# A change to a kernel

A Trainium2 kernel in Tile. Each change is traced through the code before it is run; then its result is given, and at the end why.

## The inputs

From the reference program:

~~~python
kernel_name = 'mk_gnn_resnorm_d1_gnn_r8_99b27d'
_drawn_inputs = setup_inputs
def setup_inputs(seed: int=0):
    np.random.seed(seed)
    _w = jnp.asarray
    def _rec_inputs():
        import jax
        import jax.numpy as jnp
        _gk = jax.random.key(seed)
        x = -0.0003713 + 1 * jax.random.normal(jax.random.fold_in(_gk, 1), (6250, 128), jnp.float32)
        _s = jax.random.randint(jax.random.fold_in(_gk, 2), (100000,), 0, 6250, jnp.int32)
        _d = jax.random.randint(jax.random.fold_in(_gk, 3), (100000,), 0, 6250, jnp.int32)
        _loop = jnp.arange(6250, dtype=jnp.int32)
        src = jnp.concatenate([_s, _d, _loop])
        dst = jnp.concatenate([_d, _s, _loop])
        _o = jnp.argsort(dst, stable=True)
        src = src[_o]
        dst = dst[_o]
        edge_attr_128 = 5.93493e-05 + 1.00006 * jax.random.normal(jax.random.fold_in(_gk, 11), (206250, 128), jnp.float32)
        return (x, src, dst, edge_attr_128)
    x, src, dst, edge_attr_128 = _rec_inputs()
    def _L0_gnn_setup():
        import jax, jax.numpy as jnp
        import numpy as np
        N_NODES = 12500
        N_EDGES = 75000
        HIDDEN = 128
        key = jax.random.key(seed)
        ks = jax.random.split(key, 12)
        s = 0.05
        x = jax.random.normal(ks[0], (N_NODES, HIDDEN), dtype=jnp.float32)
        edge_index = jax.random.randint(ks[1], (2, N_EDGES), 0, N_NODES, dtype=jnp.int64)
        edge_features = jax.random.normal(ks[2], (N_EDGES, HIDDEN), dtype=jnp.float32)
        global_feat = jax.random.normal(ks[3], (1, HIDDEN), dtype=jnp.float32)
        W_c = jax.random.normal(ks[4], (3 * HIDDEN, HIDDEN), dtype=jnp.float32) * s
        b_c = jnp.zeros((HIDDEN,), dtype=jnp.float32)
        W1 = jax.random.normal(ks[5], (HIDDEN, HIDDEN), dtype=jnp.float32) * s
        b1 = jnp.zeros((HIDDEN,), dtype=jnp.float32)
        W2 = jax.random.normal(ks[6], (HIDDEN, HIDDEN), dtype=jnp.float32) * s
        b2 = jnp.zeros((HIDDEN,), dtype=jnp.float32)
        W3 = jax.random.normal(ks[7], (HIDDEN, HIDDEN), dtype=jnp.float32) * s
        b3 = jnp.zeros((HIDDEN,), dtype=jnp.float32)
        return {'x': x, 'edge_index': edge_index, 'edge_features': edge_features, 'global_feat': global_feat, 'W_c': W_c, 'b_c': b_c, 'W1': W1, 'b1': b1, 'W2': W2, 'b2': b2, 'W3': W3, 'b3': b3}
    _L0_gnn_all = _L0_gnn_setup()
    _L0_gnn_in = {k: v for k, v in _L0_gnn_all.items() if k in ('global_feat', 'W_c', 'b_c', 'W1', 'b1', 'W2', 'b2', 'W3', 'b3')}
    del _L0_gnn_all
    return {'x': x, 'src': src, 'dst': dst, 'edge_attr_128': edge_attr_128, 'L0_gnn_global_feat': _L0_gnn_in['global_feat'], 'L0_gnn_W_c': _L0_gnn_in['W_c'], 'L0_gnn_b_c': _L0_gnn_in['b_c'], 'L0_gnn_W1': _L0_gnn_in['W1'], 'L0_gnn_b1': _L0_gnn_in['b1'], 'L0_gnn_W2': _L0_gnn_in['W2'], 'L0_gnn_b2': _L0_gnn_in['b2'], 'L0_gnn_W3': _L0_gnn_in['W3'], 'L0_gnn_b3': _L0_gnn_in['b3']}
def setup_inputs(seed=0):
    import zlib
    import numpy as np
    out = dict(_drawn_inputs(seed))
    spreads = {'L0_gnn_b_c': (0.0, 0.8),
     'L0_gnn_b1': (0.0, 0.8),
     'L0_gnn_b2': (0.0, 0.303),
     'L0_gnn_b3': (0.0, 0.1)}
    factors = {}
    for name, (base, spread) in spreads.items():
        noise = np.random.default_rng([zlib.crc32(name.encode()), seed]).standard_normal(out[name].shape)
        drawn = base * np.exp(spread * noise) if base else spread * noise
        out[name] = jnp.asarray(drawn.astype(out[name].dtype))
    for name, factor in factors.items():
        out[name] = (out[name] * factor).astype(out[name].dtype)
    return out
~~~

## The kernel

This version passes the check below. Parts that the changes do not touch are left out, as marked.

~~~python
from contextlib import ExitStack
import concourse.bass as bass
import concourse.tile as tile
from concourse import mybir
from concourse._compat import with_exitstack
F32 = mybir.dt.float32
BF16 = mybir.dt.bfloat16
I32 = mybir.dt.int32
I16 = mybir.dt.int16
U8 = mybir.dt.uint8
AF = mybir.ActivationFunctionType
ALU = mybir.AluOpType
DVE = mybir.EngineType.DVE
PSUM = bass.MemoryType.PSUM
P = 128
BL = 209
# ... lines 17 to 20 left out
LOAD_COLS = 6
PN = 102
STEP = 16
QUAD = 4
PAIRS = LOAD_COLS // 2
THREE = 3
# ... lines 27 to 29 left out
SOONER = 6
LOAD_CHUNKS = 6
PLACES = 2
FILL = 4
ROW = 136
SETS = 6
FILL_BUCKETS = 5
LATE_BUFS = 8
JOINED = 5
HALF = 4
EACH = 3
COPIES = EACH
EARLY = ()
SCATTER, ADDED = 1.3, 1.87
LOADED, CODED, COMPARED, GATHERED, SETTLED = 34.0, 21.0, 17.5, 14.0, 10.5
NAMED, EQUALLED, SUMMED, READY, NUMBERED = 20.0, 17.5, 14.0, 10.5, 7.5
FIRST = 24.0
LEAD = 0
SHARE = 2
PREP, SUM, FILLED = 0.85, 0.97, 0.6
# ... lines 50 to 55 stand in the diff
BANKS = 3
TABLES = 6
LANES = 12
SYNC = mybir.DependencyInfo(mybir.DependencyClass.Sync, mybir.DependencyReason.DATA)
NO_SYNC = mybir.DependencyInfo(mybir.DependencyClass.NoSync, mybir.DependencyReason.SCHED_ONLY)
@with_exitstack
def kernel_body(
    ctx: ExitStack,
    tc: tile.TileContext,
    x: bass.AP,
    src: bass.AP,
    edge_attr: bass.AP,
    global_feat: bass.AP,
    w_c: bass.AP,
    b_c: bass.AP,
    w1: bass.AP,
    b1: bass.AP,
    w2: bass.AP,
    b2: bass.AP,
    w3: bass.AP,
    b3: bass.AP,
    out: bass.AP,
):
    nc = tc.nc
    N, D = x.shape
    E = edge_attr.shape[0]
    assert D == P and E >= P
    NB = -(-N // BL)
    TB = sum(g[1] for g in GROUPS)
    NC = 2 * TB
    KB = QUAD * (NB + 1)
    assert E >= PN * NC and all(2 * g[1] % QUAD == 0 for g in GROUPS)
    assert NB * STEP <= 500 and KB <= P
    E0 = PN * NC
    T, R = divmod(E - E0, P)
    TC = T + (R > 0)
    W = D + 1
    groups = []
    s0 = c0 = 0
    for n, (size, pairs, chunks, end) in enumerate(GROUPS):
        s1 = s0 + pairs
        c1 = min(TC, c0 + size)
        groups.append((c0, c1, chunks, end, s0, s1))
# ... lines 99 to 101 left out
    rows_of = [((NB - 1) * chunks + end) * P for _, _, chunks, end, _, _ in groups]
    assert all(r <= 1 << 16 for r in rows_of)
    B_MAX = max(g[5] - g[4] for g in groups)
    Q_MAX = 2 * B_MAX // QUAD
    assert Q_MAX <= 128
    const = ctx.enter_context(tc.tile_pool(name="const", bufs=1))
# ... lines 108 to 111 left out
    ones_h = const.tile([P, P], BF16, name="ones_h")
# ... lines 113 to 115 left out
    weight_i = const.tile([P, 1], I32, name="weight_i")
# ... lines 117 to 119 left out
    sums_t = const.tile([P, NB * BL], F32, name="sums_t")
    most_of = const.tile([KB, 3 * G], F32, name="most_of")
    many_i = const.tile([1, 1], I32, name="many_i")
# ... lines 123 to 147 left out
    def rows_dma(out, in_):
        for _ in range(2):
            if put["todo"]:
                put["todo"].pop(0)()
# ... lines 152 to 154 left out
    def node_rows_of(pool, n0, n, bufs=2, load=None):
# ... lines 156 to 163 left out
    rows_p = ctx.enter_context(tc.tile_pool(name="rows", bufs=ROWS))
    sets_p = ctx.enter_context(tc.tile_pool(name="sets", bufs=1))
    with ExitStack() as phase:
        sort_p = phase.enter_context(tc.tile_pool(name="sort", bufs=5))
        pairs_in = phase.enter_context(tc.tile_pool(name="pairs_in", bufs=2))
        per = phase.enter_context(tc.tile_pool(name="per", bufs=2))
        keep = phase.enter_context(tc.tile_pool(name="keep", bufs=1))
        chunks_p = phase.enter_context(tc.tile_pool(name="chunks", bufs=8))
        own_p = phase.enter_context(tc.tile_pool(name="own", bufs=4))
        hots = phase.enter_context(tc.tile_pool(name="hots", bufs=4))
        ps = phase.enter_context(tc.tile_pool(name="ps", bufs=1, space=PSUM))
        both_ps = ps.tile([P, 4 * P], F32, name="both_ps")
        iota_ps, slot_ps, twice_ps = (both_ps[:, a:a + w] for a, w in (
            (0, BL), (2 * P, P), (3 * P, P)))
        def shared():
            nc.gpsimd.iota(iota_f, pattern=[[1, BL + 1]], base=0, channel_multiplier=0,
                           allow_small_or_imprecise_dtypes=True)
            nc.gpsimd.iota(part_f, pattern=[[0, 1]], base=0, channel_multiplier=1,
# ... lines 182 to 184 left out
            v.memset(ones_h, 1.0)
            v.memset(most_of, 0.0)
            v.memset(zero_c, 0.0)
            v.tensor_scalar(weight_i, part_f, 63.0, None, op0=ALU.add)
# ... lines 189 to 194 left out
        src_i = keep.tile([P, TC], I32, name="src_i")
# ... lines 196 to 201 left out
        pair_i = keep.tile([PN, NC], I32, name="pair_i")
        pair_block = keep.tile([PN, NC], BF16, name="pair_block")
        pair_low = pair_i.bitcast(F32)
        by_slot = keep.tile([P, P], F32, name="by_slot")
        rank_h = keep.tile([PN, PN], BF16, name="rank_h")
        unit_h = keep.tile([KB, KB], BF16, name="unit_h")
        lower_h = keep.tile([KB, KB], BF16, name="lower_h")
# ... lines 209 to 212 left out
        quad_of = keep.tile([KB, 2, QUAD], F32, name="quad_of")
        twice = keep.tile([P, P], F32, name="twice")
        half_p = keep.tile([P, 1], F32, name="half_p")
        def code_of(g):
            return float(BL * (G - 1 - g) + 1)
        def scratch(name):
            return per.tile([P, STEP * (NB + 1)], F32, name=name, bufs=1)
# ... lines 220 to 229 left out
        def own_nodes(c0, c1):
            part, node, wrap = whole_nodes(src_i[:, c0:c1], c1 - c0)
            part_i = wrap.bitcast(I32)
            nc.vector.tensor_scalar(part_i, part, 1, None, op0=ALU.add)
            low_i = node.bitcast(I32)
# ... lines 235 to 239 left out
        def node_codes(g):
            _, _, _, _, s0, s1 = groups[g]
            if s1 > s0:
                a, b = 2 * s0, 2 * s1
                part, node, wrap = whole_nodes(pair_i[:, a:b], b - a)
                quot_i = wrap.bitcast(I32)
                block = pair_block[:, a:b]
                over = scratch("third")[:PN, :b - a]
                nc.vector.tensor_scalar(quot_i, part, 1.0 / BL, 0.5 / BL - 0.5, op0=ALU.mult,
                                        op1=ALU.add)
                nc.vector.scalar_tensor_tensor(node, quot_i, -float(BL), part,
                                               op0=ALU.mult, op1=ALU.add)
# ... lines 252 to 254 left out
                nc.vector.scalar_tensor_tensor(node, block, float(BL), node,
                                               op0=ALU.mult, op1=ALU.add)
                nc.vector.tensor_sub(block, quot_i, block)
                nc.vector.tensor_scalar(pair_low[:, a:b], node, code_of(g), None, op0=ALU.add)
# ... lines 259 to 262 left out
        def fill_rows(g):
# ... lines 264 to 272 left out
            def some(b0, b1):
# ... lines 274 to 283 left out
                rows = places[place][b0 * room * P:b1 * room * P, :].rearrange(
                    "(b r) c -> b r c", b=b1 - b0)[:, room * P - tail:, :]
                sync_dma(rows.rearrange("b (p k) c -> p b (k c)", k=k),
                         fill[:, :k * ROW].unsqueeze(1).to_broadcast([P, b1 - b0, k * ROW]))
            def last():
                k = end_tail // P
                r1 = (NB - 1) * room * P + end_room * P
                sync_dma(places[place][r1 - end_tail:r1, :].rearrange("(p k) c -> p (k c)", k=k),
                         fill[:, :k * ROW])
            return [lambda b=b: some(b, min(NB - 1, b + FILL_BUCKETS))
                    for b in range(first, NB - 1, FILL_BUCKETS)] + [last]
        slot_of, pair_of = {}, {}
        slots_done, pairs_done = set(), set()
        def positions(g):
            _, _, room, end_room, s0, s1 = groups[g]
            steps = []
            sets = range(0, 2 * (s1 - s0), STEP)
            quads = 2 * (s1 - s0) // QUAD
            def size(t):
                return min(STEP, 2 * (s1 - s0) - t)
            def per_set(t):
                return size(t) // QUAD
            got = {}
            own = {}
            def opened():
                if sets:
                    slot_of[g] = per.tile([P, 2 * B_MAX], F32, name="slot", bufs=3)
                    pair_of[g] = per.tile([P, B_MAX], I32, name="pair", bufs=3)
                    own["evens"] = per.tile([KB, Q_MAX], BF16, name="evens", bufs=2)
                    own["starts"] = per.tile([KB, Q_MAX], F32, name="starts", bufs=2)
                    own["earlier"] = per.tile([KB, Q_MAX], F32, name="earlier", bufs=1)
            steps.append(opened)
            in_set, small_of = {}, {}
            def whole(t):
# ... lines 318 to 354 stand in the diff
                    part_f[:KB],
# ... lines 356 to 361 stand in the diff
                for q in range(per_set(t)):
                    nc.tensor.matmul(
                        pr[:, q * QUAD * NB:(q + 1) * QUAD * NB], ones_h[:KB, :PN],
                        spread[:, q].rearrange("k (t b) -> k t b", b=NB + 1)[:, :, :NB],
                        start=False, stop=(q == per_set(t) - 1))
            def slot_set(t):
                nc.vector.tensor_reduce(
                    slot_of[g][:PN, t:t + size(t)],
                    small_of.pop(t)[:PN, :size(t) * NB].rearrange("p (t b) -> p t b", b=NB),
                    axis=mybir.AxisListType.X, op=ALU.max)
                slots_done.update((g, t + c) for c in range(size(t)))
            def all_sets():
                small = whole(ps.tile([P, 4, P], F32, name="small", bufs=2))
                small_of["all"] = small
                nc.tensor.matmul(small[:KB, :quads], same_h, own["evens"][:, :quads],
                                 start=True, stop=True)
                nc.tensor.matmul(small[:KB, 128:128 + quads], earlier_h, own["evens"][:, :quads],
                                 start=True, stop=True)
            def all_sets2():
                small = small_of["all"]
                total = per.tile([KB, Q_MAX], F32, name="total", bufs=1)
                base = per.tile([KB, 1], F32, name="base")
                here = own["earlier"][:, :quads]
                nc.vector.tensor_tensor_scan(total[:, :quads], ones[:KB, :quads],
                                             small[:KB, :quads], 0.0, op0=ALU.mult, op1=ALU.add)
                nc.vector.tensor_sub(here, total[:, :quads], small[:KB, :quads])
                nc.vector.tensor_add(here, here, small_of.pop("all")[:KB, 128:128 + quads])
                less = per.tile([KB, 1], F32, name="less")
                full = per.tile([KB, Q_MAX], F32, name="full", bufs=1)[:, :quads]
                nc.vector.tensor_scalar(less, bucket_of[:, 2:3], float((room - end_room) * P), None,
                                        op0=ALU.mult)
                nc.vector.scalar_tensor_tensor(full, here, less, own["evens"][:, :quads],
                                               op0=ALU.add, op1=ALU.add)
                nc.vector.tensor_scalar(full, full, float(room * P) + 0.5, FAR,
                                        op0=ALU.is_gt, op1=ALU.mult)
                nc.vector.scalar_tensor_tensor(
                    base, bucket_of[:, 0:1], float(room * P), bucket_of[:, 1:2],
                    op0=ALU.mult, op1=ALU.add)
                nc.vector.scalar_tensor_tensor(
                    here, here, base, own["starts"][:, :quads], op0=ALU.add, op1=ALU.subtract)
                nc.vector.tensor_max(here, here, full)
                own["total"] = total
            def goals():
                goal = whole(ps.tile([P, 4, P], F32, name="small", bufs=2))
                small_of["goals"] = goal
                nc.tensor.matmul(goal[:KB, 128:128 + quads], minus, own["earlier"][:, :quads],
                                 start=True, stop=True)
            def all_sets3():
                last = own["total"][:, quads - 1:quads]
                much = per.tile([KB, 1], F32, name="much")
                nc.vector.scalar_tensor_tensor(
                    much, bucket_of[:, 2:3], float((room - end_room) * P), last,
                    op0=ALU.mult, op1=ALU.add)
                nc.vector.tensor_scalar(most_of[:, 3 * g:3 * g + 1], much, float(room * P) + 0.5,
                                        None, op0=ALU.is_gt)
                nc.vector.tensor_reduce(much, own["starts"][:, :quads],
# ... lines 418 to 420 left out
                if g < len(TAILS):
                    tail, end_tail = tails_of(g)
                    least, end_least = room * P - tail, end_room * P - end_tail
                    nc.vector.scalar_tensor_tensor(
                        much, bucket_of[:, 2:3], float(least - end_least), last,
                        op0=ALU.mult, op1=ALU.add)
                    nc.vector.tensor_add(much, much, bucket_of[:, 1:2])
                    nc.vector.tensor_scalar(most_of[:, 3 * g + 2:3 * g + 3], much,
                                            float(least) - 0.5, None, op0=ALU.is_lt)
            def goals3():
                by = small_of.pop("goals")[:KB, 128:128 + quads]
                half_i = per.tile([KB, 3, Q_MAX], I32, name="half_i", bufs=1)
                jump = per.tile([KB, Q_MAX, 2, QUAD], BF16, name="jump")
                nc.vector.tensor_scalar(half_i[:, 0, :quads], by, 0.5, None, op0=ALU.mult)
                nc.vector.tensor_scalar(half_i[:, 1, :quads], half_i[:, 0, :quads], 8, None,
                                        op0=ALU.arith_shift_right)
                nc.vector.tensor_scalar(half_i[:, 2, :quads], half_i[:, 0, :quads], 255, None,
                                        op0=ALU.bitwise_and)
                for h in range(2):
                    nc.vector.tensor_tensor(
                        jump[:, :quads, h],
                        quad_of[:, h].unsqueeze(1).to_broadcast([KB, quads, QUAD]),
                        half_i[:, 1 + h, :quads].unsqueeze(2).to_broadcast([KB, quads, QUAD]),
                        op=ALU.mult)
# ... lines 445 to 451 stand in the diff
                    own["starts"][:, q0:q0 + per_set(t)].unsqueeze(2).to_broadcast([KB, per_set(t), P]),
# ... lines 453 to 482 stand in the diff
            at_step(end + 1 + 2 * APART, (0, goals))
# ... lines 484 to 491 stand in the diff
            return steps
        def reduce_steps(g):
            _, _, room, end_room, _, _ = groups[g]
            src_rows = places[place_of[g]]
            loads = []
            for b in range(NB):
                count = room if b < NB - 1 else end_room
                parts = -(-count // LOAD_CHUNKS)
                cuts = [count * k // parts for k in range(parts + 1)]
                loads += [(b, lo, hi, hi == count) for lo, hi in zip(cuts, cuts[1:])]
            halves = []
            for i, (b, lo, hi, last) in enumerate(loads):
                n = -(-(hi - lo) // HALF)
                cuts = [(hi - lo) * k // n for k in range(n + 1)]
                halves += [(i, a, e) for a, e in zip(cuts, cuts[1:])]
            chunks, hots_of, parts_of = {}, {}, {}
            def load(i):
                b, lo, hi, _ = loads[i]
                t = chunks_p.tile([P, LOAD_CHUNKS, ROW], F32, name="chunks")
                chunks[i] = t
# ... lines 512 to 526 left out
            def product(n):
                i, a, e = halves[n]
                b, lo, hi, last = loads[i]
                t, hot = chunks[i], hots_of.pop(n)
                if b % 2 == 0 and lo + a == 0:
                    while len(pending) > SUMS - 1:
                        add()
                    parts_of[b // 2] = ps.tile([P, 2, BL], F32, name="part", bufs=SUMS)
# ... lines 535 to 538 left out
                if e == hi - lo:
                    del chunks[i]
                    if last and (b % 2 == 1 or b == NB - 1):
                        pending.append((b // 2, n))
            def add():
                k, _ = pending.pop(0)
                part = parts_of.pop(k)
                here = sums_t[:, 2 * k * BL:min(NB, 2 * k + 2) * BL]
# ... lines 547 to 559 left out
            for n in range(len(halves)):
                def one(n=n):
# ... lines 562 to 567 left out
                    if pending and n >= pending[0][1] + BEHIND:
                        add()
                steps.append(one)
            def end():
                while pending:
                    add()
            steps.append(end)
            return steps
        def node_rows():
            steps = []
            def flat():
                return ps.tile([P, 4, P], F32, name="small", bufs=2)
            def combine():
                turn = per.tile([P, 2, D], F32, name="turn", bufs=1)
                small = flat()
                nc.tensor.matmul(small[:, 0, :1], wc_sb[:, 2, :], cols[:, 3:4],
                                 start=True, stop=True)
                nc.vector.tensor_add(c_bias, small[:, 0, :1], cols[:, 0:1])
                small = flat()
                for k in range(2):
                    nc.tensor.transpose(small[:, k, :], wc_sb[:, k, :], ident)
                nc.vector.tensor_copy(turn, small[:, :2, :])
                small = flat()
                for k in range(2):
                    nc.tensor.matmul(small[:, k, :], turn[:, k, :], w_sb["w1"],
                                     start=True, stop=True)
                nc.vector.tensor_copy(fold, small[:, :2, :])
            def biases():
                small = flat()
                nc.tensor.matmul(small[:, 0, :1], w_sb["w1"], c_bias, start=True, stop=True)
                nc.vector.tensor_add(z_bias, small[:, 0, :1], cols[:, 1:2])
                nc.vector.tensor_scalar(neg_b2, cols[:, 2:3], -1.0, None, op0=ALU.mult)
                b2_all = per.tile([P, P], F32, name="b2_all", bufs=1)
                nc.vector.tensor_scalar(b2_all, ones, cols[:, 2:3], None, op0=ALU.mult)
                small = flat()
                nc.tensor.matmul(small[:, 0, :], ones[:1, :], b3_row, start=True, stop=False)
                nc.tensor.matmul(small[:, 0, :], b2_all, w_sb["w3"], start=False, stop=True)
                nc.vector.tensor_copy(b3_all, small[:, 0, :])
# ... lines 606 to 609 left out
            def fetch(b0):
                n0, n1 = span(b0)
                of[b0] = node_rows_of(per, n0, n1 - n0)
            def turn(b0):
                turned = flat()
                x_sb = of.pop(b0)
# ... lines 616 to 619 left out
            def turn2(b0):
                n0, n1 = span(b0)
                x_t = per.tile([P, 4 * P], F32, name="x_t", bufs=1)
                nc.vector.tensor_copy(x_t[:, :n1 - n0], of.pop(("turn", b0)).rearrange(
                    "p b n -> p (b n)")[:, :n1 - n0])
                of["x", b0] = x_t
            def first(b0):
                n0, n1 = span(b0)
                z_ps = flat().rearrange("p b n -> p (b n)")
                nc.tensor.matmul(z_ps[:, :n1 - n0], fold[:, 0, :], of.pop(("x", b0))[:, :n1 - n0],
                                 start=True, stop=True)
                of["z", b0] = z_ps
            def first2(b0):
                n0, n1 = span(b0)
                z_sb = per.tile([P, 4 * P], F32, name="z_sb", bufs=1)
                nc.vector.tensor_scalar(z_sb[:, :n1 - n0], of.pop(("z", b0))[:, :n1 - n0], z_bias,
                                        None, op0=ALU.add)
                of["out", b0] = z_sb
            def store(b0):
                n0, n1 = span(b0)
                sync_dma(z_x[:, n0:n1], of.pop(("out", b0))[:, :n1 - n0])
            steps += [combine, lambda: fetch(0), biases]
            for k, b0 in enumerate(blocks_at):
# ... lines 643 to 649 left out
                for step in (turn2, first, first2):
                    steps.append(lambda step=step, b0=b0: step(b0))
# ... lines 652 to 657 left out
        def own_pieces(g, a, b):
            own = [(g, "own", c, min(EACH, min(b, T) - c), P) for c in range(a, min(b, T), EACH)]
            if R and a < b == TC:
                own.append((g, "own", T, 1, R))
            return own
        for g, (a, b, _, _, s0, s1) in enumerate(groups):
            own = own_pieces(g, a, b)
            pairs = [(g, "pair", t, min(PAIRS, s1 - t), P) for t in range(s0, s1, PAIRS)]
            lead = 0 if g else LEAD // EACH
            parts = [(p, j) for p in own[lead:] for j in range(p[3])]
            both = [(p, j) for p in pairs for j in range(p[3])]
            mixed = [(p, j) for p in own[:lead] for j in range(p[3])] + [
# ... lines 670 to 680 left out
        number = {p: i for i, p in enumerate(pieces)}
        for i, piece in enumerate(pieces):
            if piece[1] == "own":
# ... lines 684 to 687 left out
        def load_rows(i):
# ... lines 689 to 691 left out
            if kind == "pair":
                two = rows_p.tile([P, LOAD_COLS, W], F32, name="rows")
                by_part = edge_attr[:E0, :].rearrange("(p t) d -> p t d", p=PN)
                for lo, hi in ((0, 96), (96, PN)):
                    rows_dma(two[lo:hi, :2 * k, :D], by_part[lo:hi, 2 * c:2 * (c + k), :])
                rows_at[i] = two
                return
            rows = own_rows[ring[i] % OWN]
            rows_at[i] = rows
            if r == P:
                rows_dma(
                    rows[:, :k, :D],
                    edge_attr[E0:E0 + P * T, :].rearrange("(p t) d -> p t d",
                                                          p=P)[:, c:c + k, :])
            else:
                rows_dma(rows[:r, 0, :D], edge_attr[E0 + P * T:, :])
        def code_rows(i):
            g, kind, c, k, r = pieces[i]
            if kind == "pair":
                nc.scalar.copy(rows_at[i][:PN, :2 * k, D:W],
# ... lines 712 to 714 left out
        def opened_bank(closes):
            if len(banks) == BANKS:
                banks.pop(0)()
            banks.append(closes)
            return ps.tile([P, THREE, W], F32, name="sorted", bufs=BANKS)
        def name_own(i):
# ... lines 721 to 723 left out
            for j in range(k):
                for n, (node, by) in enumerate(((node_hi, wide_h), (node_lo, ident_h))):
                    nc.tensor.matmul(out[:r, j, :r], node[:r, c + j:c + j + 1].to_broadcast([r, r]),
                                     by[:r, :r], start=(n == 0), stop=(n == 1))
        def equal_own(i):
# ... lines 729 to 733 left out
            nc.vector.tensor_tensor(
                same[:r, :k, :r], named.pop(i)[:r, :k, :r],
                node_f[:r, c:c + k].unsqueeze(2).to_broadcast([r, k, r]), op=ALU.is_equal)
        def sum_own(i):
            _, _, c, k, r = pieces[i]
            same = equal.pop(i)
# ... lines 740 to 744 left out
        def ready_own(i):
# ... lines 746 to 748 left out
            rows_at.pop(i)
            out = summed.pop(i)
            rows = own_p.tile([P, EACH, W], F32, name="own_sum", bufs=6)
            own_of[i] = rows
            nc.scalar.copy(rows[:r, :k, :], out[:r, :k, :])
        def number_own(i):
            _, _, c, k, r = pieces[i]
            rows = own_of[i]
            at = own_p.tile([P, EACH], I32, name="own_at", bufs=6)
            again = own_p.tile([P, EACH], F32, name="own_again", bufs=2)
            nc.vector.tensor_scalar(again[:r, :k], rows[:r, :k, D], most[:r], float(1 << 16),
                                    op0=ALU.is_gt, op1=ALU.mult)
            nc.vector.tensor_add(at[:r, :k], again[:r, :k], node_f[:r, c:c + k])
            own_of[i] = at, rows
        def units(i):
            if i >= len(pieces) or pieces[i][1] != "pair":
# ... lines 765 to 768 left out
        def compare(unit):
# ... lines 770 to 775 left out
            if (2 * i + n) % SHARE == 0:
                at = 2 * (c - groups[g][4] + lo) + n
                nc.vector.tensor_tensor(
                    hot[:PN, :m],
                    slot[:PN, at:at + 2 * m - 1:2].unsqueeze(2).to_broadcast([PN, m, P]),
                    slot_ps[:PN].unsqueeze(1).to_broadcast([PN, m, P]), op=ALU.is_equal)
                return
            for j in range(m):
                at = 2 * (c - groups[g][4] + lo + j) + n
                nc.scalar.activation(hot[:PN, j], by_slot[:PN], AF.Abs,
                                     bias=slot[:PN, at:at + 1], scale=-1.0)
            nc.scalar.activation(hot[:PN, :m], hot[:PN, :m], AF.Relu, bias=ones[:PN, :1],
                                 scale=-1.0)
        def gather(unit):
            i, lo, m, n = unit
            hot = hot_of.pop(unit)
            out = opened_bank(lambda: settle(unit))
            sorted_of[unit] = out
            for j in range(m):
                nc.tensor.matmul(out[:, j, :], hot[:PN, j],
                                 rows_at[i][:PN, 2 * (lo + j) + n, :], start=True, stop=True)
        def settle(unit):
# ... lines 798 to 802 left out
            out = sorted_of.pop(unit)
# ... lines 804 to 806 left out
        limits, issued = {}, {"last": None, "own": False}
        def limit(rows):
            if rows not in limits:
                limits[rows] = nc.gpsimd.alloc_register(f"limit{rows}")
                nc.gpsimd.reg_mov(limits[rows], rows)
            return limits[rows]
        def scatter_row(i, j):
            g, kind, c, k, r = pieces[i]
            if kind == "own":
                at, rows = own_of[i]
                n = c + j
                copy = EARLY[n] if n < len(EARLY) else n % COPIES
                s = nc.gpsimd.indirect_dma_start(
                    out=copy_rows(copy, 0, N + 2),
                    out_offset=bass.IndirectOffsetOnAxis(ap=at[:r, j:j + 1], axis=0),
                    in_=rows[:r, j, :D], in_offset=None, bounds_check=limit(N + 1),
                    oob_is_err=False, compute_op=ALU.add)
# ... lines 824 to 826 left out
                issued["last"], issued["own"] = s.ins, True
                return
            assert (g, c - groups[g][4] + j) in pairs_done
            rows = sets_at[i]
            dst = places[place_of[g]][:rows_of[g], :].rearrange("(n two) c -> n (two c)", two=2)
            at = pair_of[g][:, c - groups[g][4] + j:c - groups[g][4] + j + 1]
            s = nc.gpsimd.indirect_dma_start(
                out=dst, out_offset=bass.IndirectOffsetOnAxis(ap=at, axis=0),
                in_=rows[:, j].rearrange("p a b -> p (a b)"), in_offset=None,
                bounds_check=limit(rows_of[g] // 2 - 1), oob_is_err=False)
            if issued["own"]:
                tc.add_manual_dep(s.ins, issued["last"].name, NO_SYNC,
                                  reason="one order of all scatters")
            issued["last"], issued["own"] = s.ins, False
            tc.declare_no_dep(s.ins, group="scatter",
                              reason="no two edges of a group have one position")
# ... lines 843 to 845 left out
        def tables():
# ... lines 847 to 850 left out
            at = per.tile([KB, 6], F32, name="at_k", bufs=1)
            bucket_at["at"] = at
            for q in range(1, QUAD):
                cmp(at[:, q:q + 1], part, q * (NB + 1) - 0.5, ALU.is_gt)
            v.tensor_add(at[:, 0:1], at[:, 1:2], at[:, 2:3])
            for q in range(3, QUAD):
                v.tensor_add(at[:, 0:1], at[:, 0:1], at[:, q:q + 1])
            cmp(at[:, 4:5], at[:, 0:1], -float(NB + 1), ALU.mult)
            v.tensor_add(at[:, 4:5], at[:, 4:5], part)
            quad, bucket = at[:, 0:1], at[:, 4:5]
# ... lines 861 to 865 left out
            for q in range(QUAD):
                v.memset(q_row[:, q * (NB + 1):(q + 1) * (NB + 1)], float(q))
                v.tensor_copy(b_row[:, q * (NB + 1):(q + 1) * (NB + 1)], iota_f[:, :NB + 1])
# ... lines 869 to 873 left out
            v.tensor_mul(lower_h, q_same, later)
# ... lines 875 to 878 left out
        def more_tables():
# ... lines 880 to 882 left out
            at = bucket_at["at"]
            quad, bucket = at[:, 0:1], at[:, 4:5]
            v.tensor_copy(bucket_of[:, 0:1], bucket)
            cmp(bucket_of[:, 1:2], bucket, NB - 0.5, ALU.is_gt, ALU.mult, FAR)
            cmp(bucket_of[:, 2:3], bucket, NB - 1.0, ALU.is_equal)
            cmp(quad_of[:, 1], iota_f[:KB, :QUAD], quad, ALU.is_equal)
            cmp(quad_of[:, 0], quad_of[:, 1], 256.0, ALU.mult)
            cmp(half_p, part_f, 63.5, ALU.is_gt, ALU.mult, -64.0)
            v.tensor_add(half_p, half_p, part_f)
            cmp(twice[:, :64], iota_f[:, :64], 2.0, ALU.mult)
            v.tensor_copy(twice[:, 64:], twice[:, :64])
            cmp(by_slot[:, :64], twice[:, :64], float(MARK), ALU.add)
            cmp(by_slot[:, 64:], twice[:, 64:], float(MARK + 1), ALU.add)
            v.tensor_copy(slot_ps, by_slot)
            v.tensor_copy(twice_ps, twice)
            cmp(rank_h, iota_f[:PN, :PN], part_f[:PN], ALU.is_equal, ALU.mult, float(MARK))
            before = scratch("first")[:PN, :PN]
            cmp(before, iota_f[:PN, :PN], part_f[:PN], ALU.is_gt)
            v.tensor_add(rank_h, rank_h, before)
        ET = mybir.EngineType
        with tc.manual_schedule(engines={ET.PE, ET.DVE, ET.Activation, ET.SP}):
# ... lines 904 to 907 left out
            sync_dma(pair_i, src[:E0].rearrange("(p t) -> p t", p=PN))
# ... lines 909 to 914 left out
            for rows in own_rows:
                nc.scalar.copy(rows[:, :, D:W], weight.unsqueeze(1).to_broadcast([P, EACH, 1]))
# ... lines 917 to 923 left out
            for p, j in issues:
# ... lines 925 to 928 left out
                now += SCATTER if p[1] == "pair" else ADDED
                ends[i] = now
            early = [i for i, t in enumerate(begins) if t < LOADED]
# ... lines 932 to 944 left out
            def weights():
# ... lines 946 to 948 left out
                for i, v in enumerate((b_c, b1, b2, global_feat.rearrange("o d -> (o d)"))):
# ... lines 950 to 953 left out
            def fetch_zx(k):
                n0, w = node_tiles[k]
                if k < ROWS:
                    t = rows_p.tile([P, LOAD_COLS, W], F32, name="rows")
# ... lines 958 to 965 left out
            def when(t, step):
                events.append((t, len(events), step))
            def over(steps, t0, t1):
                for k, step in enumerate(steps):
# ... lines 970 to 1001 left out
            def count_over():
                small = ps.tile([P, 4, P], F32, name="small", bufs=2)
# ... lines 1004 to 1009 left out
            paired = [i for i in range(len(pieces)) if pieces[i][1] == "pair"]
            for k in range(len(node_tiles)):
                if k < ROWS:
                    at = begins[paired[k - ROWS]] - GATHERED + 8.0
                else:
                    at = begins[paired[k - ROWS - SETS]] + 10.0
# ... lines 1016 to 1046 left out
    ps = ctx.enter_context(tc.tile_pool(name="ps_mlp", bufs=1, space=PSUM))
    many = nc.values_load(many_i[:1, :1], min_val=0, max_val=3 * G * KB)
    def node_layers(merged):
# ... lines 1050 to 1086 left out
        def last_layer(now, n0, w):
            mv, stats, at = now["mv"], now["stats"], now["at"]
# ... lines 1089 to 1106 left out
        def norm(now, last):
            mv, nb = now["mv"], now["at"]
# ... lines 1109 to 1227 left out
    slow = ctx.enter_context(tc.tile_pool(name="slow", bufs=1))
    with tc.If(many > 0):
# ... lines 1230 to 1235 left out
        with tc.For_i(0, E // every, 1) as i:
            rows = slow.tile([P, W], F32, name="slow_rows")
# ... lines 1238 to 1272 left out
            at = slow.tile([P, 1], I32, name="slow_at")
# ... lines 1274 to 1309 left out
~~~

## The check

Each version is built for the chip and then run in the instruction-level simulator with its race detector on. The run must end, and the outputs must be finite and agree with the reference within bounds. A version can fail by a data race, a semaphore race, a deadlock, NaN or inf, wrong values, a read of memory that it has not written, or a refusal by the build. The simulator fills memory that was never written with NaN and refuses most reads of bytes that still belong to an earlier tile. Tile gives a tile its slot at its first write; tiles of one tag take their slots in the order in which the code first writes them, while other ready work may be reordered; a deadlock over slots is found when the kernel is built.

## Change 1, to the kernel above

~~~diff
--- before.py
+++ after.py
@@ -50,6 +50,7 @@
 TOGETHER, BEHIND = 2, 4
 NODES = (2, 6)
 APART = 3
+BATCH = 4
 SUMS = 2
 ROWS = 9
 OWN = 9
@@ -318,37 +319,44 @@
                 return t.rearrange("p a b -> p (a b)")
             def count_set(t):
                 n = size(t)
-                ib = pairs_in.tile([PN, STEP, NB + 1], BF16, name="pair_ib")[:, :n]
+                ib = pairs_in.tile([PN, STEP, NB + 1], BF16, name="pair_ib", bufs=5)[:, :n]
                 in_set[t] = ib
                 cols = slice(2 * s0 + t, 2 * s0 + t + n)
                 nc.vector.tensor_tensor(
                     ib, pair_block[:, cols].unsqueeze(2).to_broadcast([PN, n, NB + 1]),
                     iota_ps[:PN, :NB + 1].unsqueeze(1).to_broadcast([PN, n, NB + 1]),
                     op=ALU.is_equal)
-            def counted(t):
+            def counted(ts):
                 small = whole(ps.tile([P, 4, P], F32, name="small", bufs=2))
-                small_of[t] = small
-                for q in range(per_set(t)):
-                    nc.tensor.matmul(
-                        small[:KB, 500 + q:501 + q],
-                        in_set[t][:, q * QUAD:(q + 1) * QUAD].rearrange("p t b -> p (t b)"),
-                        ones_h[:PN, :1], start=True, stop=True)
-            def even_set(t):
-                q0 = t // QUAD
-                even_i = per.tile([KB, STEP // QUAD], I32, name="even_i")[:, :per_set(t)]
-                nc.vector.tensor_scalar(even_i, small_of[t][:KB, 500:500 + per_set(t)], 1.0, None,
+                small_of["counts", ts] = small
+                for t in ts:
+                    for q in range(per_set(t)):
+                        k = t // QUAD + q - ts[0] // QUAD
+                        nc.tensor.matmul(
+                            small[:KB, k:k + 1],
+                            in_set[t][:, q * QUAD:(q + 1) * QUAD].rearrange("p t b -> p (t b)"),
+                            ones_h[:PN, :1], start=True, stop=True)
+            def quads_of(ts):
+                return slice(ts[0] // QUAD, ts[-1] // QUAD + per_set(ts[-1]))
+            def even_set(ts):
+                at = quads_of(ts)
+                n = at.stop - at.start
+                even_i = per.tile([KB, BATCH * STEP // QUAD], I32, name="even_i")[:, :n]
+                nc.vector.tensor_scalar(even_i, small_of["counts", ts][:KB, :n], 1.0, None,
                                         op0=ALU.add)
                 nc.vector.tensor_scalar(even_i, even_i, 510, None, op0=ALU.bitwise_and)
-                nc.vector.tensor_copy(own["evens"][:, q0:q0 + per_set(t)], even_i)
-            def evened(t):
-                q0 = t // QUAD
-                nc.tensor.matmul(small_of[t][:KB, 506:506 + per_set(t)], lower_h,
-                                 own["evens"][:, q0:q0 + per_set(t)], start=True, stop=True)
+                nc.vector.tensor_copy(own["evens"][:, at], even_i)
+            def evened(ts):
+                at = quads_of(ts)
+                nc.tensor.matmul(small_of["counts", ts][:KB, P:P + at.stop - at.start], lower_h,
+                                 own["evens"][:, at], start=True, stop=True)
+            def started(ts):
+                at = quads_of(ts)
+                nc.vector.tensor_copy(own["starts"][:, at],
+                                      small_of.pop(("counts", ts))[:KB, P:P + at.stop - at.start])
             def rank_set(t):
                 q0 = t // QUAD
-                nc.vector.tensor_copy(own["starts"][:, q0:q0 + per_set(t)],
-                                      small_of[t][:KB, 506:506 + per_set(t)])
-                spread = pairs_in.tile([KB, STEP // QUAD, P], BF16, name="spread")[:, :per_set(t), :KB]
+                spread = pairs_in.tile([KB, STEP // QUAD, P], BF16, name="spread", bufs=3)[:, :per_set(t), :KB]
                 spread_of[t] = spread
                 nc.vector.scalar_tensor_tensor(
                     spread, iota_ps[:KB, :KB].unsqueeze(1).to_broadcast([KB, per_set(t), KB]),
@@ -356,6 +364,7 @@
                     own["starts"][:, q0:q0 + per_set(t)].unsqueeze(2).to_broadcast([KB, per_set(t), KB]),
                     op0=ALU.is_equal, op1=ALU.mult)
             def ranked(t):
+                small_of[t] = whole(ps.tile([P, 4, P], F32, name="small", bufs=2))
                 pr = small_of[t][:PN, :size(t) * NB]
                 spread = spread_of.pop(t)
                 nc.tensor.matmul(pr, rank_h, in_set.pop(t)[:, :, :NB], start=True, stop=False)
@@ -445,7 +454,7 @@
                 got["jump"] = jump
             def pair_set(t):
                 q0 = t // QUAD
-                past = pairs_in.tile([KB, STEP // QUAD, P], BF16, name="spread")[:, :per_set(t)]
+                past = pairs_in.tile([KB, STEP // QUAD, P], BF16, name="spread", bufs=3)[:, :per_set(t)]
                 spread_of["pair", t] = past
                 nc.vector.tensor_tensor(
                     past, twice_ps[:KB].unsqueeze(1).to_broadcast([KB, per_set(t), P]),
@@ -453,30 +462,45 @@
                     op=ALU.is_ge)
             def paired(t):
                 q0, past = t // QUAD, spread_of.pop(("pair", t))
-                small = whole(ps.tile([P, 4, P], F32, name="small", bufs=2))
-                small_of["pair", t] = small
+                ts = batch_of[t]
+                if t == ts[0]:
+                    small_of["pair", ts] = whole(ps.tile([P, 4, P], F32, name="small", bufs=2))
+                small = small_of["pair", ts][:, t - ts[0]:]
                 for q in range(per_set(t)):
                     for h in range(2):
                         nc.tensor.matmul(small[:, q * QUAD:(q + 1) * QUAD], past[:, q],
                                          got["jump"][:, q0 + q, h], start=(h == 0), stop=(h == 1))
-            def pair_set2(t):
-                at = small_of.pop(("pair", t))[:, :size(t)].rearrange("p (b two) -> p b two", two=2)
-                for n in range(2):
-                    rows = slice(64 * n, 64 * n + 64)
-                    nc.vector.tensor_scalar(pair_of[g][rows, t // 2:(t + size(t)) // 2],
-                                            at[rows, :, n], half_p[rows], None, op0=ALU.add)
-                pairs_done.update((g, t // 2 + c) for c in range(size(t) // 2))
+            def pair_set2(ts):
+                t, n = ts[0], ts[-1] + size(ts[-1]) - ts[0]
+                at = small_of.pop(("pair", ts))[:, :n].rearrange("p (b two) -> p b two", two=2)
+                for h in range(2):
+                    rows = slice(64 * h, 64 * h + 64)
+                    nc.vector.tensor_scalar(pair_of[g][rows, t // 2:(t + n) // 2],
+                                            at[rows, :, h], half_p[rows], None, op0=ALU.add)
+                pairs_done.update((g, t // 2 + c) for c in range(n // 2))
             if not sets:
                 return steps
             spread_of = {}
             lanes = {}
             def at_step(k, *todo):
                 lanes.setdefault(k, []).extend(todo)
-            for n, t in enumerate(sets):
-                for k, step in enumerate((count_set, counted, even_set, evened, rank_set, ranked,
-                                          slot_set)):
-                    at_step(8 * n + APART * k, (6 - k, lambda step=step, t=t: step(t)))
-            end = 8 * (len(sets) - 1) + 4 * APART
+            nb = -(-len(sets) // BATCH)
+            batches = [tuple(sets[len(sets) * m // nb:len(sets) * (m + 1) // nb])
+                       for m in range(nb)]
+            batch_of = {t: ts for ts in batches for t in ts}
+            base = 0
+            for ts in batches:
+                n = len(ts)
+                gap = 4 * n - 1
+                for k, t in enumerate(ts):
+                    at_step(base + 4 * k, (6, lambda t=t: count_set(t)))
+                    at_step(base + gap + 9 + 5 * k, (2, lambda t=t: rank_set(t)))
+                    at_step(base + gap + 12 + 5 * k, (1, lambda t=t: ranked(t)))
+                    at_step(base + gap + 15 + 5 * k, (0, lambda t=t: slot_set(t)))
+                for k, step in enumerate((counted, even_set, evened, started)):
+                    at_step(base + gap + APART * k, (5 - k, lambda step=step, ts=ts: step(ts)))
+                base += 8 * n
+                end = base - 8 * n + gap + 3 * APART
             at_step(end + 1, (-1, all_sets))
             at_step(end + 1 + APART, (0, all_sets2))
             at_step(end + 2 + APART, (1, all_sets3))
@@ -484,8 +508,10 @@
             end += 1 + 3 * APART
             at_step(end, (-1, goals3))
             for n, t in enumerate(sets):
-                for k, step in enumerate((pair_set, paired, pair_set2)):
+                for k, step in enumerate((pair_set, paired)):
                     at_step(end + 4 * n + APART * k, (3 - k, lambda step=step, t=t: step(t)))
+                if t == batch_of[t][-1]:
+                    at_step(end + 4 * n + 2 * APART, (1, lambda t=t: pair_set2(batch_of[t])))
             for k in range(max(lanes) + 1):
                 steps.append(lambda todo=sorted(lanes.get(k, []), key=lambda e: e[0]): [
                     step() for _, step in todo])
~~~

### Trace

1. Hunks in the diff's order.
 - `BATCH = 4` is a new constant.
 - `count_set` gives `pair_ib` five slots.
 - `counted`, `even_set` and `evened` take a tuple `ts` of sets and one PSUM "small" tile, with counts at columns 0.. and starts at column 128...
 - A new `started` copies the starts out of PSUM, and `rank_set` loses that copy. "spread" gets three slots.
 - `ranked` opens its own "small" tile.
 - `paired` and `pair_set2` share one "small" tile per batch.
 - The schedule replaces `8 * n + APART * k` with per-batch places `base`, `gap` and priorities.

2. Shapes of `counted`. A batch has at most 4 sets of at most 16 columns, so at most 4*16/4 = 16 quads. `k = t // QUAD + q - ts[0] // QUAD` runs 0..15; for ts = (0,16,32,48), t = 48, q = 3 gives 12+3-0 = 15. The outputs `small[:KB, k:k + 1]` stay clear of column 128. `evened` writes `P:P + at.stop - at.start`, which is 128..143 in the same 512-column bank. `even_i` has `BATCH * STEP // QUAD` = 16 columns. These fit.

3. Does `start=True` on one column damage another? The Trainium skill's PSUM page says the flag clears the written bits over the bank and leaves the data. Every count matmul is a complete group (`start=True, stop=True`), so no later accumulation needs the cleared bits. In `paired`, the h = 0 and h = 1 matmuls of one column range are adjacent on the tensor engine, so no other start of that tile falls between them.

4. "small" slots, two of them. For batches of 4 and 4 with base 0: gap = 15, counted at 15, started at 24, ranked at 27, 32, 37, 42, slot_set at 30, 35, 40, 45. The second batch has base 32 and counted at 47. At most one tile is live here.
 The last batch, with G0 = base + gap: all_sets at G0+10, all_sets2 at +13; ranked at +12, +17, +22, +27, each released three steps later; goals at +16, goals3 at +19; first paired at +22, pair_set2 at +37; next batch's paired at +38. The count never exceeds two within one group. How node rows interleave stands in left-out lines.

5. "pair_ib" with five slots: batch one fills four at steps 0, 4, 8, 12. Batch two's first count_set at 32 takes the fifth; the next at 36 needs the tile released by ranked at 27. At 40 the tile ranked at 32 is free, and at 44 the one ranked at 37. That rotation closes.

6. Who writes `own["starts"]` before `rank_set` reads it? Formerly `rank_set` itself did the copy `nc.vector.tensor_copy(own["starts"][:, q0:q0 + per_set(t)], ...)` just before its `scalar_tensor_tensor`. Now only `started` writes it, and `rank_set` still reads `own["starts"][:, q0:q0 + per_set(t)].unsqueeze(2).to_broadcast([KB, per_set(t), KB])`.

7. Places of the two. For the first batch with n = 4, base = 0, gap = 15, k = 0, the first inner loop does `at_step(base + gap + 9 + 5 * k, (2, lambda t=t: rank_set(t)))`, which is lane 24 with priority 2. The second inner loop does `at_step(base + gap + APART * k, (5 - k, ...))`; for `started`, k = 3, so lane 15 + 9 = 24 and priority 5 - 3 = 2. Both have the same lane and the same priority.

8. Which runs first? `at_step` extends the lane's list, and the loop over `ts` that appends rank_set precedes the loop that appends started. The lane is `sorted(..., key=lambda e: e[0])`, a stable sort that compares only the priority. So the list holds rank_set(0) first, then started. At lane 24 the code traces rank_set(0), then started(ts).

9. Could another writer fill those bytes? `opened` only calls `per.tile` for "starts"; it writes nothing. `all_sets2` and `all_sets3` read it. So for group 0's first batch the vector instruction in rank_set(0) reads columns 0..3 of a tile with no earlier write in code order. Dependencies follow the traced order, so the later copy becomes a write after the read and cannot be moved ahead to feed it; the block's engines are also in `tc.manual_schedule`.

10. A middle batch, if the first two have 4 sets each: base = 32, lane 32+15+9 = 56. Again rank_set(16*4 = 64) comes before started for quads 16..31, and those columns are equally unwritten. Batches of other lengths keep the same equality, since 9 + 5*0 = 3*APART for any gap. For k >= 1 the read falls five lanes or more after `started`, and is sound. The tile has `bufs=2`, so a later group reuses bytes of an earlier tile, which is still not this tile's data.

11. Remaining places. `pair_set2` takes n = ts[-1] + size - ts[0], at most 64 columns, and writes `t // 2:(t + n) // 2`, matching the old indices. `pairs_done` is now filled per batch; whether the scatter's assertion meets it depends on left-out event times. `spread` with three slots rotates between rank_set and pair_set; each release follows its matmul, three steps later.

12. Weighing. The fault of steps 7 to 9 is certain on any schedule: the first set of every batch ranks with starts that have not been copied yet. The first occurrence is in the first group with pairs, on a tile that has had no write at all. It should show as a read of unwritten memory, before any NaN travels to an output. If the builder objects to a read of a tile that has no slot, it would be the same fault reported earlier. The assertion times and the node-row interleaving are only possible extra faults. The forecast is a failure by reading memory never written.

Verdict before the run: it reads memory that it has not written, or goes out of bounds (chance of passing: 4 in 100).

### Result

The version read memory that it had not written, or went out of bounds.

~~~text
RuntimeError: Attempt to read data for sbuf tensor starts_262 (id: 76) accessed memory that's uninitialized
~~~

## Trying a fix

Steps 6 to 9 found this fault: `starts_262` is `own["starts"]`, read by `rank_set` before `started` writes it, both at priority 2 in one lane. The repair must put `started` first; lowering `5 - k` does so for every batch.

~~~diff
--- before.py
+++ after.py
@@ -499,5 +499,5 @@
                     at_step(base + gap + 15 + 5 * k, (0, lambda t=t: slot_set(t)))
                 for k, step in enumerate((counted, even_set, evened, started)):
-                    at_step(base + gap + APART * k, (5 - k, lambda step=step, ts=ts: step(ts)))
+                    at_step(base + gap + APART * k, (4 - k, lambda step=step, ts=ts: step(ts)))
                 base += 8 * n
                 end = base - 8 * n + gap + 3 * APART
~~~

`started` gets priority 1 and sorts before `rank_set` at 2 in the shared lane, so every batch copies its starts before the read. No place moves, and slots and space stay the same. The other three steps keep their order. What remains is what the first fault may have hidden: later faults of the run in the simulator, since the version had already been traced and built. These weigh less than the certain fault did. Chance of passing: 77 in 100.

The patched version passed the check.

The pass confirms that `started` ahead of `rank_set` removes the unwritten read, and that no fault hidden behind it failed this check; the patched version was not run on a chip. The patch cures the fault: the lanes, the batches and the slots stay, and nothing is given up. Giving `rank_set` priority 3 would also put it after `started`; that was not run. The forecast's open points rested on left-out lines.

## Why change 1 failed

The deciding rule comes from the code: the steps of a lane are issued in priority order, and a stable sort leaves a tie in the order of appending. Before the change, `rank_set` held the copy itself, ahead of its read, so no tie could arise. By the code, a chip would be harmed too: the comparison would use whatever the bytes held, and the ranking matmuls would get a wrong spread (not run).

The trace in hindsight. Steps 7 and 8 decided it, and step 9 ruled out another writer. Recounted for batches of 4 sets each, lane 56 of the middle batch in step 10 and the "small" places up to +38 in step 4 hold.

Steps 4 and 11 left open the node-row interleaving and the event times behind the assertion on `pairs_done`, since those lines are left out. The patched version passed with the same batch places, so in this check neither broke it.

To carry over. When a copy is split out of the step that reads it and both are placed in a lane sorted by priority, compute the writer's and the reader's lane and priority for the first trip, and where they tie, follow the order in which they were appended.
